# Five-hop graph kernel: last filter weight product fed from the split ring, reordered tile turns, smaller parameter load and finer adjacency loads

A Trainium2 kernel in raw Bass, reviewed for correctness before it was run.

## The reference

~~~python
import numpy as np
import jax
import jax.numpy as jnp
def _softmax(x, axis=-1):
    return jax.nn.softmax(x, axis=axis)
def _gelu(x):
    return jax.nn.gelu(x, approximate=True)
def _silu(x):
    return jax.nn.silu(x)
def _sigmoid(x):
    return jax.nn.sigmoid(x)
def _layernorm(x, axis=-1, eps=1e-05):
    m = jnp.mean(x, axis=axis, keepdims=True)
    v = jnp.var(x, axis=axis, keepdims=True)
    return (x - m) / jnp.sqrt(v + eps)
def _scatter_add(tgt, idx, src, axis=0):
    return tgt.at[idx].add(src)
def _segment_sum(src, seg, n):
    return jax.ops.segment_sum(src, seg, n)
kernel_name = 'mk_adj_resnorm_d2_adj_r2_2b12ed'
def setup_inputs(seed: int=0):
    np.random.seed(seed)
    _w = jnp.asarray
    def _rec_inputs():
        import jax
        import jax.numpy as jnp
        _gk = jax.random.key(seed)
        x = -0.000929 + 1 * jax.random.normal(jax.random.fold_in(_gk, 1), (2048, 128), jnp.float32)
        _w = (1.0 + jnp.arange(2048, dtype=jnp.float32)) ** (-0.5)
        _w = _w / _w.mean()
        _pij = jnp.clip(0.000976562 * _w[:, None] * _w[None, :], 0.0, 1.0)
        _a = jax.random.uniform(jax.random.fold_in(_gk, 2), (2048, 2048)) < _pij
        _a = jnp.logical_or(_a, jnp.eye(2048, dtype=bool))
        _af = _a.astype(jnp.float32)
        _af = _af * jax.random.uniform(jax.random.fold_in(_gk, 3), (2048, 2048), jnp.float32, 0.05, 1)
        adj = _af
        return (x, adj)
    x, adj = _rec_inputs()
    def _L0_gnn_setup():
        import jax, jax.numpy as jnp
        import numpy as np
        N = 4096
        D = 128
        key = jax.random.key(seed)
        kx, ka, kw1, kw2 = jax.random.split(key, 4)
        x = jax.random.normal(kx, (N, D), dtype=jnp.float32)
        A = jax.random.uniform(ka, (N, N), dtype=jnp.float32)
        s = 0.05
        W1 = jax.random.normal(kw1, (D, D), dtype=jnp.float32) * s
        b1 = jnp.zeros((D,), dtype=jnp.float32)
        W2 = jax.random.normal(kw2, (D, D), dtype=jnp.float32) * s
        b2 = jnp.zeros((D,), dtype=jnp.float32)
        return {'x': x, 'A': A, 'W1': W1, 'b1': b1, 'W2': W2, 'b2': b2}
    _L0_gnn_all = _L0_gnn_setup()
    _L0_gnn_in = {k: v for k, v in _L0_gnn_all.items() if k in ('W1', 'b1', 'W2', 'b2')}
    del _L0_gnn_all
    def _L1_gnn_setup():
        import jax, jax.numpy as jnp
        import numpy as np
        N = 4096
        F_IN = 128
        FILTERS = 128
        EDGE_PROB = 0.004
        key = jax.random.key(seed)
        k_x, k_a, k_w1, k_w2, k_w3 = jax.random.split(key, 5)
        x = jax.random.normal(k_x, (N, F_IN), dtype=jnp.float32)
        A = (jax.random.uniform(k_a, (N, N)) < EDGE_PROB).astype(jnp.float32)
        scale = 1.0 / np.sqrt(F_IN)
        W1 = jax.random.normal(k_w1, (F_IN, FILTERS), dtype=jnp.float32) * scale
        W2 = jax.random.normal(k_w2, (F_IN, FILTERS), dtype=jnp.float32) * scale
        W3 = jax.random.normal(k_w3, (F_IN, FILTERS), dtype=jnp.float32) * scale
        return {'x': x, 'A': A, 'W1': W1, 'W2': W2, 'W3': W3}
    _L1_gnn_all = _L1_gnn_setup()
    _L1_gnn_in = {k: v for k, v in _L1_gnn_all.items() if k in ('W1', 'W2', 'W3')}
    del _L1_gnn_all
    return {'x': x, 'adj': adj, 'L0_gnn_W1': _L0_gnn_in['W1'], 'L0_gnn_b1': _L0_gnn_in['b1'], 'L0_gnn_W2': _L0_gnn_in['W2'], 'L0_gnn_b2': _L0_gnn_in['b2'], 'L1_gnn_W1': _L1_gnn_in['W1'], 'L1_gnn_W2': _L1_gnn_in['W2'], 'L1_gnn_W3': _L1_gnn_in['W3']}
def reference(x, adj, L0_gnn_W1, L0_gnn_b1, L0_gnn_W2, L0_gnn_b2, L1_gnn_W1, L1_gnn_W2, L1_gnn_W3):
    import jax
    import jax.numpy as jnp
    def _L0_gnn_ref(x, A, W1, b1, W2, b2):
        import jax, jax.numpy as jnp
        import numpy as np
        N = 4096
        D = 128
        h = jax.nn.relu(jnp.matmul(A, jnp.matmul(x, W1)) + b1)
        h = jax.nn.relu(jnp.matmul(A, jnp.matmul(h, W2)) + b2)
        return h
    def _L1_gnn_ref(x, A, W1, W2, W3):
        import jax, jax.numpy as jnp
        import numpy as np
        N = 4096
        F_IN = 128
        FILTERS = 128
        EDGE_PROB = 0.004
        A2 = A @ A
        A3 = A2 @ A
        f1 = A @ x @ W1
        f2 = A2 @ x @ W2
        f3 = A3 @ x @ W3
        return (f1 + f2 + f3) / 3.0
    x = _layernorm(x + _L0_gnn_ref(x, adj, L0_gnn_W1, L0_gnn_b1, L0_gnn_W2, L0_gnn_b2), axis=-1)
    x = _layernorm(x + _L1_gnn_ref(x, adj, L1_gnn_W1, L1_gnn_W2, L1_gnn_W3), axis=-1)
    return x
_drawn_inputs = setup_inputs
def setup_inputs(seed=0):
    import zlib
    import numpy as np
    out = dict(_drawn_inputs(seed))
    spreads = {'L0_gnn_b1': (0.0, 0.1), 'L0_gnn_b2': (0.0, 0.1)}
    factors = {}
    for name, (base, spread) in spreads.items():
        noise = np.random.default_rng([zlib.crc32(name.encode()), seed]).standard_normal(out[name].shape)
        drawn = base * np.exp(spread * noise) if base else spread * noise
        out[name] = jnp.asarray(drawn.astype(out[name].dtype))
    for name, factor in factors.items():
        out[name] = (out[name] * factor).astype(out[name].dtype)
    return out
~~~

## The kernel before

This version passed the check below.

~~~python
from contextlib import ExitStack
import concourse.bass as bass
from concourse import mybir
P = 128
N = 2048
D = 128
TILES = N // P
CHUNK = 512
CHUNKS = N // CHUNK
TPC = CHUNK // P
GROUPS = 4
STREAMED = TILES // GROUPS - 1
BLOCKS = GROUPS * STREAMED
RING = 4
HOPS = 5
NORMED = (1, 4)
HALVES = 2
EPS = 1e-5
WIDE = TILES
LIFTS = {0: 0, 2: 1, 3: 2}
X_GROUPS = ((0, 1), (1, 4), (4, 8), (8, 12), (12, 16))
WARM = 9
FIRST = 3
IN_FLIGHT = 16
F32 = mybir.dt.float32
F32R = mybir.dt.float32r
ALU = mybir.AluOpType
ACT = mybir.ActivationFunctionType
W2, B1, B2 = 0, D, D + 1
V3 = B2 + 1
PARAMS = V3 + D
TURNS = {0: ((0, 4), (1, 4)) * 4,
         1: ((0, 12), (1, 4), (0, 4), (1, 12)),
         2: ((0, 8), (1, 8), (0, 4), (1, 4), (0, 4), (1, 4))}
WIDE_AFTER = {(0, 1): 8, (2, 0): 9, (2, 1): 11}
def tile_order(hop):
    order, done = [], [0] * CHUNKS
    for c, count in TURNS.get(hop, ((0, TILES), (1, TILES))) + ((2, TILES), (3, TILES)):
        order += [(hop, c, done[c] + t) for t in range(count)]
        done[c] += count
    return order
def all_steps():
    order = [step for hop in range(HOPS) for step in tile_order(hop)]
    after = {order.index((hop, c, TILES - 1)) + WIDE_AFTER.get((hop, c), 5): (hop, c, WIDE)
             for hop in LIFTS for c in range(CHUNKS)}
    steps = []
    for at, step in enumerate(order):
        steps.append(step)
        if at in after:
            steps.append(after[at])
    return steps
STEPS = all_steps()
def streamed(k):
    return k % (STREAMED + 1) != STREAMED
def end_of(hop, c):
    return STEPS.index((hop, c, TILES - 1)) + 1
def post_step(hop, c):
    if hop == 0:
        return STEPS.index((hop, c, WIDE)) + 4
    return end_of(hop, c) + (8 if (hop, c) == (2, 1) else 4)
BEFORE = [0]
for _, _, _k in STEPS:
    BEFORE.append(BEFORE[-1] + streamed(_k))
ITEMS = BEFORE[-1]
CLOSE = {"stats": (1, 3), "moments": (2, 4), "apply": (4, 5, 7, 8), "high": 9, "low": 10}
WIDELY = {"stats": (2, 6), "moments": (4, 8), "apply": (7, 8, 10, 11), "high": 12, "low": 14}
OVERHANG = 12
LIFT_PARTS = {(0, 2, 0): 1, (1, 2, 0): 2}
def item_of(hop, c):
    return BEFORE[STEPS.index((hop, c, WIDE))]
def evacuations(n):
    return [(hop, c) for hop in range(HOPS) for c in range(CHUNKS) if (hop, c) != (HOPS - 1, CHUNKS - 1)
            and (item_of(hop, c) + 1 if hop == 0 else BEFORE[end_of(hop, c)]) + RING == n]
def norm_plan(hop, c):
    return CLOSE if hop == HOPS - 1 or c == CHUNKS - 1 else WIDELY
def norms(n, part, at=None):
    return [(hop, c) for later in range(OVERHANG + RING) for hop, c in posts(n, later) if hop in NORMED
            and later == (norm_plan(hop, c)[part] if at is None else norm_plan(hop, c)[part][at])]
def posts(n, later):
    return [(hop, c) for hop in range(HOPS) for c in range(CHUNKS)
            if (hop, c) != (HOPS - 1, CHUNKS - 1) and BEFORE[post_step(hop, c)] + RING + later == n]
def graph_layers(nc: bass.Bass, a_t, x_rows, params, lifts, out_rows):
    with ExitStack() as ctx:
        place = [1152]
        def sb(name, shape, dt=F32):
            at = place[0]
            size = 4
            for n in shape[1:]:
                size *= n
            place[0] += (size + 31) // 32 * 32
            return nc.alloc_sbuf_tensor_at(name, shape, dt, offset=at)
        def psum(name, shape, dt=F32):
            return ctx.enter_context(nc.psum_tensor(name, shape, dt))
        def sem(name):
            return ctx.enter_context(nc.semaphore(name))
        adj = sb("adj", [P, CHUNKS, BLOCKS, CHUNK])
        resident_high = sb("resident_high", [P, CHUNKS, GROUPS, CHUNK], F32R)
        resident_raw = nc.alloc_sbuf_tensor_at("resident_raw", [P, CHUNKS, GROUPS, CHUNK], F32, offset=place[0])
        resident_low = sb("resident_low", [P, CHUNKS, GROUPS, CHUNK], F32R)
        ring_high = sb("ring_high", [P, RING, CHUNK], F32R)
        ring_low = sb("ring_low", [P, RING, CHUNK], F32R)
        operand_high = sb("operand_high", [P, 2, TILES, D], F32R)
        operand_low = sb("operand_low", [P, 2, TILES, D], F32R)
        nodes = sb("nodes", [P, TILES, D])
        chunk_t = sb("chunk_t", [P, CHUNK])
        par = sb("par", [P, PARAMS])
        lift_high = sb("lift_high", [P, len(LIFTS), D], F32R)
        lift_raw = nc.alloc_sbuf_tensor_at("lift_raw", [P, len(LIFTS), D], F32, offset=place[0])
        lift_low = sb("lift_low", [P, len(LIFTS), D], F32R)
        ident = sb("ident", [P, P])
        stats = sb("stats", [P, TPC, 6])
        moments = sb("moments", [P, TPC, 2])
        variance = sb("variance", [P, TPC])
        neg_mean = sb("neg_mean", [P, TPC])
        exponent = sb("exponent", [P, TPC])
        rstd = sb("rstd", [P, TPC])
        shift = sb("shift", [P, TPC])
        filters = psum("filters", [P, CHUNKS, CHUNK])
        pair = psum("pair", [P, 2, CHUNK])
        turned = psum("turned", [P, TPC, D])
        weighted = psum("weighted", [P, TPC, D])
        adj_in = [[sem(f"adj_in{c}_{n}") for n in range(BLOCKS)] for c in range(CHUNKS)]
        resident_in = [[sem(f"resident_in{c}_{j}") for j in range(GROUPS)] for c in range(CHUNKS)]
        x_in = [sem(f"x_in{g}") for g in range(len(X_GROUPS))]
        layer_0_in = sem("layer_0_in")
        lifts_in = sem("lifts_in")
        layer_1_in = sem("layer_1_in")
        warm_ready = sem("warm_ready")
        ident_zero = sem("ident_zero")
        ident_ready = sem("ident_ready")
        high_ready = sem("high_ready")
        low_ready = sem("low_ready")
        high_used = sem("high_used")
        low_used = sem("low_used")
        resident_high_ready = sem("resident_high_ready")
        resident_low_ready = sem("resident_low_ready")
        lift_high_ready = sem("lift_high_ready")
        lift_low_ready = sem("lift_low_ready")
        chunk_summed = sem("chunk_summed")
        chunk_evacuated = sem("chunk_evacuated")
        post_multiplied = sem("post_multiplied")
        operand_high_ready = sem("operand_high_ready")
        operand_low_ready = sem("operand_low_ready")
        residual_added = sem("residual_added")
        stats_ready = sem("stats_ready")
        moments_ready = sem("moments_ready")
        mean_ready = sem("mean_ready")
        variance_ready = sem("variance_ready")
        exponent_ready = sem("exponent_ready")
        rstd_ready = sem("rstd_ready")
        shift_ready = sem("shift_ready")
        normalised = sem("normalised")
        last_normalised = sem("last_normalised")
        out_stored = sem("out_stored")
        block = ctx.enter_context(nc.Block())
        half_tiles = TPC // HALVES
        last_hop_groups = [slice(c * TPC, (c + 1) * TPC) for c in range(CHUNKS - 1)]
        last_hop_groups += [slice(t, t + half_tiles) for t in range(TILES - TPC, TILES, half_tiles)]
        last_banks = [weighted, turned]
        halves = [slice(h * half_tiles, (h + 1) * half_tiles) for h in range(HALVES)]
        whole_groups = len(NORMED) * CHUNKS - 1
        def sums_of(hop, c):
            if hop in (0, 1, 4):
                return filters[:, c, :]
            if hop == 2:
                return filters[:, 3, :] if c == 2 else pair[:, c % 3, :]
            return pair[:, (c + 1) % 2, :]
        def operands(hop, c):
            return len(X_GROUPS) + hop * CHUNKS + c + 1
        def residuals(hop, c):
            return NORMED.index(hop) * CHUNKS + c + 1
        def half_of(hop, c, half):
            return (residuals(hop, c) - 1) * HALVES + half
        def alone(c, k):
            return c < 2 and k < 2 * TPC
        def arrival(c, k):
            j, i = k // (STREAMED + 1), k % (STREAMED + 1)
            if i == STREAMED:
                return resident_in[c][j]
            return adj_in[c][j * STREAMED + (i if alone(c, k) else 0)]
        def residents(c, k):
            order = tile_order(0)
            return sum(not streamed(tile) for _, _, tile in order[:order.index((0, c, k)) + 1])
        def sets(hop):
            return 1 if hop == 0 else 2
        def lift_set(n):
            return slice(0, 1) if n == 1 else slice(1, len(LIFTS))
        @block.sync
        def _(sp):
            def load(c, k):
                j, i = k // (STREAMED + 1), k % (STREAMED + 1)
                if i == STREAMED:
                    sp.dma_start(resident_raw[:, c, j, :], a_t[c, :, k, :]).then_inc(arrival(c, k), 16)
                elif alone(c, k):
                    sp.dma_start(adj[:, c, j * STREAMED + i, :], a_t[c, :, k, :]).then_inc(arrival(c, k), 16)
                elif i == 0:
                    group = slice(j * STREAMED, (j + 1) * STREAMED)
                    sp.dma_start(adj[:, c, group, :], a_t[c, :, k:k + STREAMED, :]).then_inc(arrival(c, k), 16)
            def load_x(g):
                part = slice(*X_GROUPS[g])
                sp.dma_start(nodes[:, part, :], x_rows[:, part, :]).then_inc(x_in[g], 16)
            load_x(0)
            load_x(1)
            tiles = [(c, k) for hop, c, k in tile_order(0)]
            for n, (c, k) in enumerate(tiles):
                if n < FIRST:
                    continue
                for g, (first, _) in enumerate(X_GROUPS):
                    if g > 1 and (c, k) == (0, first):
                        load_x(g)
                if n >= IN_FLIGHT:
                    sp.wait_ge(arrival(*tiles[n - IN_FLIGHT]), 16)
                load(c, k)
                if n == 24:
                    sp.dma_start(lift_raw[:, lift_set(1), :], lifts[:, lift_set(1), :]).then_inc(lifts_in, 16)
                    sp.dma_start(par[:, W2:V3], params[:, W2:V3]).then_inc(layer_0_in, 16)
            sp.dma_start(lift_raw[:, lift_set(2), :], lifts[:, lift_set(2), :]).then_inc(lifts_in, 16)
            sp.dma_start(par[:, V3:], params[:, V3:]).then_inc(layer_1_in, 16)
            for n, tiles in enumerate(last_hop_groups):
                if n < CHUNKS - 1:
                    sp.wait_ge(normalised, (CHUNKS + n + 1) * TPC)
                else:
                    sp.wait_ge(last_normalised, n - CHUNKS + 2)
                sp.dma_start(out_rows[:, tiles, :], nodes[:, tiles, :]).then_inc(out_stored, 16)
            sp.wait_ge(out_stored, 16 * len(last_hop_groups))
        @block.gpsimd
        def _(pool):
            nc.gpsimd.memset(ident[:], 0.0).then_inc(ident_zero, 1)
            pool.wait_ge(ident_zero, 1)
            nc.gpsimd.affine_select(out=ident[:], in_=ident[:], compare_op=ALU.not_equal, fill=1.0, base=0,
                                    pattern=[[-1, P]], channel_multiplier=1).then_inc(ident_ready, 1)
            nc.gpsimd.memset(exponent[:], -0.5).then_inc(exponent_ready, 1)
            pool.wait_ge(exponent_ready, 1)
            for m in range((whole_groups + 1) * HALVES):
                n, half = m // HALVES, m % HALVES
                part = halves[half]
                if n:
                    pool.wait_ge(normalised, (n - 1) * TPC + (half + 1) * half_tiles)
                pool.wait_ge(variance_ready, m + 1)
                nc.gpsimd.tensor_tensor(rstd[:, part], variance[:, part], exponent[:, part], ALU.pow
                                        ).then_inc(rstd_ready, 1)
                if n < whole_groups:
                    pool.wait_ge(rstd_ready, m + 1)
                    pool.wait_ge(mean_ready, m + 1)
                    nc.gpsimd.tensor_tensor(shift[:, part], neg_mean[:, part], rstd[:, part], ALU.mult
                                            ).then_inc(shift_ready, 1)
        @block.tensor
        def _(pe):
            def bank_free(hop, c):
                if hop in (0, 2, 3) and c > 0:
                    pe.wait_ge(operand_low_ready, operands(hop, c - 1))
                elif hop in NORMED and c > 0:
                    pe.wait_ge(residual_added, residuals(hop, c - 1))
                elif hop == 2:
                    pe.wait_ge(residual_added, CHUNKS)
            def post(hop, c):
                pe.wait_ge(chunk_evacuated, hop * CHUNKS + c + 1)
                if (hop, c) == (1, 0):
                    pe.wait_ge(ident_ready, 1)
                elif (hop, c) == (3, 0):
                    pe.wait_ge(layer_1_in, 16)
                elif (hop, c) == (0, 0):
                    pe.wait_ge(layer_0_in, 16)
                bank_free(hop, c)
                for t in range(TPC):
                    tile = chunk_t[:, t * P:(t + 1) * P]
                    if hop in (0, 3):
                        w = V3 if hop else W2
                        last = nc.tensor.matmul(weighted[:, t, :], tile, par[:, w:w + D], start=True, stop=True)
                    else:
                        last = nc.tensor.transpose(turned[:, t, :], tile, ident[:])
                last.then_inc(post_multiplied, 1)
            def tile_products(hop, c, k, n):
                j, i = k // (STREAMED + 1), k % (STREAMED + 1)
                if k == WIDE:
                    bank = filters[:, c, :] if hop else pair[:, c % 2, :]
                    y_high, y_low = lift_high[:, LIFTS[hop], :], lift_low[:, LIFTS[hop], :]
                    first, last = hop < 3, hop == 0
                    if c == 0 and hop < 3:
                        pe.wait_ge(lift_low_ready, sets(hop))
                else:
                    bank = sums_of(hop, c)
                    y_high, y_low = operand_high[:, hop % 2, k, :], operand_low[:, hop % 2, k, :]
                    first, last = k == 0 and hop != 4, k == TILES - 1
                if i < STREAMED:
                    a_high, a_low = ring_high[:, n % RING, :], ring_low[:, n % RING, :]
                    pe.wait_ge(high_ready, n + 1)
                else:
                    a_high, a_low = resident_high[:, c, j, :], resident_low[:, c, j, :]
                    if hop == 0:
                        pe.wait_ge(resident_high_ready, residents(c, k))
                nc.tensor.matmul(bank, y_low, a_high, start=first, stop=False)
                used = nc.tensor.matmul(bank, y_high, a_high, start=False, stop=False)
                if i < STREAMED:
                    used.then_inc(high_used, 1)
                    pe.wait_ge(low_ready, n + 1)
                elif hop == 0:
                    pe.wait_ge(resident_low_ready, residents(c, k))
                used = nc.tensor.matmul(bank, y_high, a_low, start=False, stop=last)
                if i < STREAMED:
                    used.then_inc(low_used, 1)
                if k == TILES - 1:
                    used.then_inc(chunk_summed, 1)
            def warm():
                nc.tensor.matmul(turned[:, 0, :], chunk_t[:, 0:P], chunk_t[:, 0:P], start=True, stop=True)
            pe.wait_ge(warm_ready, 1)
            for _ in range(WARM):
                warm()
            n = 0
            for at, (hop, c, k) in enumerate(STEPS):
                for h in range(HOPS):
                    for chunk in range(CHUNKS):
                        if (h, chunk) != (HOPS - 1, CHUNKS - 1) and post_step(h, chunk) == at:
                            post(h, chunk)
                if hop == 0 and c == 0:
                    for g, (first, _) in enumerate(X_GROUPS):
                        if first == k:
                            pe.wait_ge(operand_low_ready, g + 1)
                elif c == 0 and k % TPC == 0 and k != WIDE:
                    pe.wait_ge(operand_low_ready, operands(hop - 1, k // TPC))
                tile_products(hop, c, k, n)
                n += streamed(k)
                if at < FIRST:
                    warm()
            pe.wait_ge(residual_added, residuals(HOPS - 1, CHUNKS - 2))
            for half in range(HALVES):
                bank = last_banks[half]
                tiles = last_hop_groups[CHUNKS - 1 + half]
                nc.tensor.matmul(bank[:, 0:half_tiles, :], ident[:], nodes[:, tiles, :], start=True, stop=False)
                pe.wait_ge(chunk_evacuated, HOPS * CHUNKS + half)
                for t in range(half_tiles):
                    k = half * half_tiles + t
                    last = nc.tensor.matmul(bank[:, t, :], chunk_t[:, k * P:(k + 1) * P], ident[:],
                                            start=False, stop=(t == half_tiles - 1))
                last.then_inc(post_multiplied, 1)
        @block.scalar
        def _(act):
            def evacuate(hop, c):
                if hop == 0:
                    act.wait_ge(low_used, item_of(hop, c) + 1)
                else:
                    act.wait_ge(chunk_summed, hop * CHUNKS + c + 1)
                if hop or c:
                    act.wait_ge(post_multiplied, hop * CHUNKS + c)
                if hop < 2:
                    if (hop, c) == (0, 0):
                        act.wait_ge(layer_0_in, 16)
                    b = B2 if hop else B1
                    source = sums_of(hop, c) if hop else pair[:, c % 2, :]
                    nc.scalar.activation(chunk_t[:], source, ACT.Relu, bias=par[:, b:b + 1]).then_inc(chunk_evacuated, 1)
                elif hop < 4:
                    nc.scalar.activation(chunk_t[:], sums_of(hop, c), ACT.Copy).then_inc(chunk_evacuated, 1)
                else:
                    nc.scalar.activation(chunk_t[:], sums_of(hop, c), ACT.Copy, scale=1.0 / 3.0
                                         ).then_inc(chunk_evacuated, 1)
            def operand_tiles(hop, c):
                part = slice(c * TPC, (c + 1) * TPC)
                if hop == 1:
                    act.wait_ge(normalised, (c + 1) * TPC)
                    source = nodes[:, part, :]
                else:
                    act.wait_ge(post_multiplied, hop * CHUNKS + c + 1)
                    source = turned[:] if hop == 2 else weighted[:]
                nc.scalar.activation(operand_high[:, (hop + 1) % 2, part, :], source, ACT.Copy
                                     ).then_inc(operand_high_ready, 1)
            def x_tiles(g):
                part = slice(*X_GROUPS[g])
                act.wait_ge(x_in[g], 16)
                nc.scalar.activation(operand_high[:, 0, part, :], nodes[:, part, :], ACT.Copy
                                     ).then_inc(operand_high_ready, 1)
            def lift_part(n):
                act.wait_ge(lifts_in, 16 * n)
                nc.scalar.activation(lift_high[:, lift_set(n), :], lift_raw[:, lift_set(n), :], ACT.Copy
                                     ).then_inc(lift_high_ready, 1)
            def norm_apply(hop, c, t):
                tile = nodes[:, c * TPC + t, :]
                if t % half_tiles == 0:
                    act.wait_ge(shift_ready, half_of(hop, c, t // half_tiles) + 1)
                nc.scalar.activation(tile, tile, ACT.Identity, bias=shift[:, t:t + 1], scale=rstd[:, t:t + 1]
                                     ).then_inc(normalised, 1)
            def visits(n):
                for hop, c in evacuations(n):
                    evacuate(hop, c)
                for hop, c in posts(n, 0):
                    if hop in (0, 2, 3):
                        operand_tiles(hop, c)
                for t in range(TPC):
                    for hop, c in norms(n, "apply", t):
                        norm_apply(hop, c, t)
                for hop, c in norms(n, "high"):
                    if hop == 1:
                        operand_tiles(hop, c)
            for k in range(FIRST):
                act.dma_start(adj[:, 0, k, :], a_t[0, :, k, :]).then_inc(adj_in[0][k], 16)
            n = 0
            for hop, c, k in STEPS:
                j, i = k // (STREAMED + 1), k % (STREAMED + 1)
                if hop == 0 and c == 0:
                    for g, (first, _) in enumerate(X_GROUPS):
                        if first == k:
                            x_tiles(g)
                if (hop, c, k) in LIFT_PARTS:
                    lift_part(LIFT_PARTS[hop, c, k])
                if i < STREAMED:
                    visits(n)
                    if n >= RING:
                        act.wait_ge(high_used, n - RING + 1)
                        act.wait_ge(low_ready, n - RING + 1)
                    if k == WIDE:
                        act.wait_ge(chunk_summed, hop * CHUNKS + c + 1)
                        source = sums_of(hop, c)
                    else:
                        if hop == 0:
                            act.wait_ge(arrival(c, k), 16)
                        source = adj[:, c, j * STREAMED + i, :]
                    nc.scalar.activation(ring_high[:, n % RING, :], source, ACT.Copy).then_inc(high_ready, 1)
                    n += 1
                elif hop == 0:
                    act.wait_ge(arrival(c, k), 16)
                    nc.scalar.activation(resident_high[:, c, j, :], resident_raw[:, c, j, :], ACT.Copy
                                         ).then_inc(resident_high_ready, 1)
            for n in range(ITEMS, ITEMS + OVERHANG):
                visits(n)
            act.wait_ge(chunk_summed, HOPS * CHUNKS)
            act.wait_ge(post_multiplied, HOPS * CHUNKS - 1)
            for half in range(HALVES):
                part = slice(half * half_tiles * P, (half + 1) * half_tiles * P)
                nc.scalar.activation(chunk_t[:, part], filters[:, CHUNKS - 1, part], ACT.Copy, scale=1.0 / 3.0
                                     ).then_inc(chunk_evacuated, 1)
        @block.vector
        def _(dve):
            def residual(hop, c):
                group = nodes[:, c * TPC:(c + 1) * TPC, :]
                dve.wait_ge(post_multiplied, hop * CHUNKS + c + 1)
                if (hop, c) == (4, 0):
                    dve.wait_ge(normalised, CHUNKS * TPC)
                nc.vector.tensor_tensor(group, turned[:], group, ALU.add).then_inc(residual_added, 1)
            def norm_stats(hop, c, half, rows):
                for t in range(half_tiles):
                    last = nc.vector.bn_stats(stats[:, half * half_tiles + t, :], rows[:, t, :])
                last.then_inc(stats_ready, 1)
            def norm_moments(hop, c, half):
                m = half_of(hop, c, half)
                part = halves[half]
                dve.wait_ge(stats_ready, m + 1)
                for t in range(half_tiles):
                    t += half * half_tiles
                    last = nc.vector.bn_aggr(moments[:, t, :], stats[:, t, :])
                last.then_inc(moments_ready, 1)
                dve.wait_ge(moments_ready, m + 1)
                if m >= HALVES:
                    dve.wait_ge(shift_ready, m - HALVES + 1)
                nc.vector.tensor_scalar(variance[:, part], moments[:, part, 1], EPS, None, ALU.add
                                        ).then_inc(variance_ready, 1)
            def norm_mean(half):
                part = halves[half]
                nc.vector.tensor_scalar(neg_mean[:, part], moments[:, part, 0], -1.0, None, ALU.mult
                                        ).then_inc(mean_ready, 1)
            def operand_tiles(hop, c):
                part = slice(c * TPC, (c + 1) * TPC)
                dve.wait_ge(operand_high_ready, operands(hop, c))
                high, low = operand_high[:, (hop + 1) % 2, part, :], operand_low[:, (hop + 1) % 2, part, :]
                source = {1: nodes[:, part, :], 2: turned[:]}.get(hop, weighted[:])
                nc.vector.tensor_tensor(low, source, high.bitcast(F32), ALU.subtract).then_inc(operand_low_ready, 1)
            def x_tiles(g):
                part = slice(*X_GROUPS[g])
                dve.wait_ge(operand_high_ready, g + 1)
                nc.vector.tensor_tensor(operand_low[:, 0, part, :], nodes[:, part, :],
                                        operand_high[:, 0, part, :].bitcast(F32), ALU.subtract
                                        ).then_inc(operand_low_ready, 1)
            def lift_part(n):
                dve.wait_ge(lift_high_ready, n)
                nc.vector.tensor_tensor(lift_low[:, lift_set(n), :], lift_raw[:, lift_set(n), :],
                                        lift_high[:, lift_set(n), :].bitcast(F32), ALU.subtract
                                        ).then_inc(lift_low_ready, 1)
            def visits(n):
                for hop, c in posts(n, 0):
                    if hop in NORMED:
                        residual(hop, c)
                for hop, c in posts(n, 1):
                    if hop in (0, 2, 3):
                        operand_tiles(hop, c)
                for half in range(HALVES):
                    for hop, c in norms(n, "stats", half):
                        first = c * TPC + half * half_tiles
                        dve.wait_ge(residual_added, residuals(hop, c))
                        norm_stats(hop, c, half, nodes[:, first:first + half_tiles, :])
                    for hop, c in norms(n, "moments", half):
                        norm_moments(hop, c, half)
                        norm_mean(half)
                for hop, c in norms(n, "low"):
                    if hop == 1:
                        operand_tiles(hop, c)
            nc.vector.memset(chunk_t[:, 0:P], 0.0).then_inc(warm_ready, 1)
            n = 0
            for hop, c, k in STEPS:
                j, i = k // (STREAMED + 1), k % (STREAMED + 1)
                if hop == 0 and c == 0:
                    for g, (first, _) in enumerate(X_GROUPS):
                        if first == k:
                            x_tiles(g)
                if (hop, c, k) in LIFT_PARTS:
                    lift_part(LIFT_PARTS[hop, c, k])
                if i < STREAMED:
                    visits(n)
                    if n >= RING:
                        dve.wait_ge(low_used, n - RING + 1)
                    dve.wait_ge(high_ready, n + 1)
                    source = sums_of(hop, c) if k == WIDE else adj[:, c, j * STREAMED + i, :]
                    nc.vector.tensor_tensor(ring_low[:, n % RING, :], source, ring_high[:, n % RING, :].bitcast(F32),
                                            ALU.subtract).then_inc(low_ready, 1)
                    n += 1
                elif hop == 0:
                    dve.wait_ge(resident_high_ready, residents(c, k))
                    nc.vector.tensor_tensor(resident_low[:, c, j, :], resident_raw[:, c, j, :],
                                            resident_high[:, c, j, :].bitcast(F32), ALU.subtract
                                            ).then_inc(resident_low_ready, 1)
            for n in range(ITEMS, ITEMS + OVERHANG):
                visits(n)
            hop, c = HOPS - 1, CHUNKS - 1
            for half in range(HALVES):
                dve.wait_ge(post_multiplied, HOPS * CHUNKS + half)
                norm_stats(hop, c, half, last_banks[half])
                norm_moments(hop, c, half)
            for half in range(HALVES):
                first = c * TPC + half * half_tiles
                dve.wait_ge(rstd_ready, half_of(hop, c, half) + 1)
                for t in range(half_tiles):
                    at = half * half_tiles + t
                    last = nc.vector.tensor_scalar(nodes[:, first + t, :], last_banks[half][:, t, :],
                                                   moments[:, at, 0:1], rstd[:, at:at + 1], ALU.subtract, ALU.mult)
                last.then_inc(last_normalised, 1)
def kernel(x, adj, L0_gnn_W1, L0_gnn_b1, L0_gnn_W2, L0_gnn_b2, L1_gnn_W1, L1_gnn_W2, L1_gnn_W3):
    import numpy as np
    import concourse.bacc as bacc
    from concourse.bass_utils import run_bass_kernel_spmd
    x, adj = np.asarray(x), np.asarray(adj)
    arrays = {
        "a_t": adj.reshape(CHUNKS, CHUNK, TILES, P).transpose(0, 3, 2, 1),
        "x_rows": x.reshape(TILES, P, D).transpose(1, 0, 2),
        "params": np.concatenate([np.asarray(L0_gnn_W2), np.asarray(L0_gnn_b1)[:, None],
                                  np.asarray(L0_gnn_b2)[:, None], np.asarray(L1_gnn_W3)], axis=1),
        "lifts": np.stack([np.asarray(L0_gnn_W1), np.asarray(L1_gnn_W1), np.asarray(L1_gnn_W2)], axis=1),
    }
    arrays = {name: np.ascontiguousarray(a) for name, a in arrays.items()}
    nc = bacc.Bacc("TRN2", target_bir_lowering=False, num_devices=1, dynamic_dma_scratch_size=1024)
    ins = [nc.dram_tensor(name, a.shape, F32, kind="ExternalInput").ap() for name, a in arrays.items()]
    out_rows = nc.dram_tensor("out_rows", (P, TILES, D), F32, kind="ExternalOutput").ap()
    graph_layers(nc, *ins, out_rows)
    r = run_bass_kernel_spmd(nc, [arrays], core_ids=[0])
    return np.asarray(r.results[0]["out_rows"]).transpose(1, 0, 2).reshape(N, D)
~~~

## The change

The product with the third filter weight no longer goes through an evacuated fp32 chunk. `third_filter` multiplies the high and low ring slots that the hop 3 wide step already holds by a high/low split of W3, so the hop 3 evacuations disappear. W3 is loaded late into lift slot 0, once the first layer's weight there is finished with. Several turns in hops 1 and 2 take resident tiles first, so the tensor engine has work that needs no fresh ring slot. Chunks 0 and 1 now load every adjacency tile on its own semaphore.

~~~diff
--- before.py
+++ after.py
@@ -17,8 +17,9 @@
 HALVES = 2
 EPS = 1e-5
 WIDE = TILES
 LIFTS = {0: 0, 2: 1, 3: 2}
+LAST_LIFT = 0
 X_GROUPS = ((0, 1), (1, 4), (4, 8), (8, 12), (12, 16))
 WARM = 9
 FIRST = 3
 IN_FLIGHT = 16
@@ -26,20 +27,24 @@
 F32R = mybir.dt.float32r
 ALU = mybir.AluOpType
 ACT = mybir.ActivationFunctionType
 W2, B1, B2 = 0, D, D + 1
-V3 = B2 + 1
-PARAMS = V3 + D
-TURNS = {0: ((0, 4), (1, 4)) * 4,
-         1: ((0, 12), (1, 4), (0, 4), (1, 12)),
-         2: ((0, 8), (1, 8), (0, 4), (1, 4), (0, 4), (1, 4))}
+PARAMS = B2 + 1
+def streamed(k):
+    return k % (STREAMED + 1) != STREAMED
+def resident_first(tiles):
+    return sorted(tiles, key=lambda k: streamed(k) or k == TILES - 1)
+ALL = range(TILES)
+TURNS = {0: [(c, range(g, g + TPC)) for g in range(0, TILES, TPC) for c in (0, 1)] + [(2, ALL), (3, ALL)],
+         1: [(0, range(0, 12)), (1, range(0, 4)), (0, range(12, 16)), (1, resident_first(range(4, 16))),
+             (2, resident_first(ALL)), (3, resident_first(ALL))],
+         2: [(0, resident_first(range(0, 8))), (1, resident_first(range(0, 8))), (0, range(8, 12)), (1, range(8, 12)),
+             (0, range(12, 16)), (1, range(12, 16)), (2, ALL), (3, ALL)]}
 WIDE_AFTER = {(0, 1): 8, (2, 0): 9, (2, 1): 11}
 def tile_order(hop):
-    order, done = [], [0] * CHUNKS
-    for c, count in TURNS.get(hop, ((0, TILES), (1, TILES))) + ((2, TILES), (3, TILES)):
-        order += [(hop, c, done[c] + t) for t in range(count)]
-        done[c] += count
-    return order
+    return [(hop, c, k) for c, tiles in TURNS.get(hop, [(c, ALL) for c in range(CHUNKS)]) for k in tiles]
+def first_of(hop, c):
+    return next(k for _, chunk, k in tile_order(hop) if chunk == c)
 def all_steps():
     order = [step for hop in range(HOPS) for step in tile_order(hop)]
     after = {order.index((hop, c, TILES - 1)) + WIDE_AFTER.get((hop, c), 5): (hop, c, WIDE)
              for hop in LIFTS for c in range(CHUNKS)}
@@ -49,24 +54,22 @@
         if at in after:
             steps.append(after[at])
     return steps
 STEPS = all_steps()
-def streamed(k):
-    return k % (STREAMED + 1) != STREAMED
 def end_of(hop, c):
     return STEPS.index((hop, c, TILES - 1)) + 1
 def post_step(hop, c):
-    if hop == 0:
-        return STEPS.index((hop, c, WIDE)) + 4
+    if hop in (0, 3):
+        return STEPS.index((hop, c, WIDE)) + (4 if hop == 0 else 1)
     return end_of(hop, c) + (8 if (hop, c) == (2, 1) else 4)
 BEFORE = [0]
 for _, _, _k in STEPS:
     BEFORE.append(BEFORE[-1] + streamed(_k))
 ITEMS = BEFORE[-1]
 CLOSE = {"stats": (1, 3), "moments": (2, 4), "apply": (4, 5, 7, 8), "high": 9, "low": 10}
 WIDELY = {"stats": (2, 6), "moments": (4, 8), "apply": (7, 8, 10, 11), "high": 12, "low": 14}
 OVERHANG = 12
-LIFT_PARTS = {(0, 2, 0): 1, (1, 2, 0): 2}
+LIFT_PARTS = {(0, 2, 0): 1, (1, 2, 0): 2, (2, 2, 0): 3}
 def item_of(hop, c):
     return BEFORE[STEPS.index((hop, c, WIDE))]
 def evacuations(n):
     return [(hop, c) for hop in range(HOPS) for c in range(CHUNKS) if (hop, c) != (HOPS - 1, CHUNKS - 1)
@@ -123,9 +126,8 @@
         resident_in = [[sem(f"resident_in{c}_{j}") for j in range(GROUPS)] for c in range(CHUNKS)]
         x_in = [sem(f"x_in{g}") for g in range(len(X_GROUPS))]
         layer_0_in = sem("layer_0_in")
         lifts_in = sem("lifts_in")
-        layer_1_in = sem("layer_1_in")
         warm_ready = sem("warm_ready")
         ident_zero = sem("ident_zero")
         ident_ready = sem("ident_ready")
         high_ready = sem("high_ready")
@@ -171,9 +173,9 @@
             return NORMED.index(hop) * CHUNKS + c + 1
         def half_of(hop, c, half):
             return (residuals(hop, c) - 1) * HALVES + half
         def alone(c, k):
-            return c < 2 and k < 2 * TPC
+            return c < 2
         def arrival(c, k):
             j, i = k // (STREAMED + 1), k % (STREAMED + 1)
             if i == STREAMED:
                 return resident_in[c][j]
@@ -181,11 +183,11 @@
         def residents(c, k):
             order = tile_order(0)
             return sum(not streamed(tile) for _, _, tile in order[:order.index((0, c, k)) + 1])
         def sets(hop):
-            return 1 if hop == 0 else 2
+            return {0: 1, 2: 2, 3: 3}[hop]
         def lift_set(n):
-            return slice(0, 1) if n == 1 else slice(1, len(LIFTS))
+            return slice(1, len(LIFTS)) if n == 2 else slice(0, 1)
         @block.sync
         def _(sp):
             def load(c, k):
                 j, i = k // (STREAMED + 1), k % (STREAMED + 1)
@@ -212,11 +214,12 @@
                     sp.wait_ge(arrival(*tiles[n - IN_FLIGHT]), 16)
                 load(c, k)
                 if n == 24:
                     sp.dma_start(lift_raw[:, lift_set(1), :], lifts[:, lift_set(1), :]).then_inc(lifts_in, 16)
-                    sp.dma_start(par[:, W2:V3], params[:, W2:V3]).then_inc(layer_0_in, 16)
+                    sp.dma_start(par[:], params[:]).then_inc(layer_0_in, 16)
             sp.dma_start(lift_raw[:, lift_set(2), :], lifts[:, lift_set(2), :]).then_inc(lifts_in, 16)
-            sp.dma_start(par[:, V3:], params[:, V3:]).then_inc(layer_1_in, 16)
+            sp.wait_ge(post_multiplied, CHUNKS)
+            sp.dma_start(lift_raw[:, lift_set(3), :], lifts[:, len(LIFTS):, :]).then_inc(lifts_in, 16)
             for n, tiles in enumerate(last_hop_groups):
                 if n < CHUNKS - 1:
                     sp.wait_ge(normalised, (CHUNKS + n + 1) * TPC)
                 else:
@@ -253,43 +256,53 @@
                     pe.wait_ge(residual_added, residuals(hop, c - 1))
                 elif hop == 2:
                     pe.wait_ge(residual_added, CHUNKS)
             def post(hop, c):
-                pe.wait_ge(chunk_evacuated, hop * CHUNKS + c + 1)
+                pe.wait_ge(chunk_evacuated, (hop - (hop > 3)) * CHUNKS + c + 1)
                 if (hop, c) == (1, 0):
                     pe.wait_ge(ident_ready, 1)
-                elif (hop, c) == (3, 0):
-                    pe.wait_ge(layer_1_in, 16)
                 elif (hop, c) == (0, 0):
                     pe.wait_ge(layer_0_in, 16)
                 bank_free(hop, c)
                 for t in range(TPC):
                     tile = chunk_t[:, t * P:(t + 1) * P]
-                    if hop in (0, 3):
-                        w = V3 if hop else W2
-                        last = nc.tensor.matmul(weighted[:, t, :], tile, par[:, w:w + D], start=True, stop=True)
+                    if hop == 0:
+                        last = nc.tensor.matmul(weighted[:, t, :], tile, par[:, W2:W2 + D], start=True, stop=True)
                     else:
                         last = nc.tensor.transpose(turned[:, t, :], tile, ident[:])
+                last.then_inc(post_multiplied, 1)
+            def third_filter(c, n):
+                bank_free(3, c)
+                pe.wait_ge(low_ready, n + 1)
+                w_high, w_low = lift_high[:, LAST_LIFT, :], lift_low[:, LAST_LIFT, :]
+                for t in range(TPC):
+                    tile = slice(t * P, (t + 1) * P)
+                    z_high, z_low = ring_high[:, n % RING, tile], ring_low[:, n % RING, tile]
+                    nc.tensor.matmul(weighted[:, t, :], z_low, w_high, start=True, stop=False)
+                    nc.tensor.matmul(weighted[:, t, :], z_high, w_high, start=False, stop=False)
+                    last = nc.tensor.matmul(weighted[:, t, :], z_high, w_low, start=False, stop=True)
                 last.then_inc(post_multiplied, 1)
             def tile_products(hop, c, k, n):
                 j, i = k // (STREAMED + 1), k % (STREAMED + 1)
                 if k == WIDE:
                     bank = filters[:, c, :] if hop else pair[:, c % 2, :]
                     y_high, y_low = lift_high[:, LIFTS[hop], :], lift_low[:, LIFTS[hop], :]
                     first, last = hop < 3, hop == 0
-                    if c == 0 and hop < 3:
+                    if c == 0:
                         pe.wait_ge(lift_low_ready, sets(hop))
                 else:
                     bank = sums_of(hop, c)
                     y_high, y_low = operand_high[:, hop % 2, k, :], operand_low[:, hop % 2, k, :]
-                    first, last = k == 0 and hop != 4, k == TILES - 1
+                    first, last = k == first_of(hop, c) and hop != 4, k == TILES - 1
                 if i < STREAMED:
                     a_high, a_low = ring_high[:, n % RING, :], ring_low[:, n % RING, :]
                     pe.wait_ge(high_ready, n + 1)
                 else:
                     a_high, a_low = resident_high[:, c, j, :], resident_low[:, c, j, :]
                     if hop == 0:
                         pe.wait_ge(resident_high_ready, residents(c, k))
+                if hop == 3 and k == WIDE:
+                    third_filter(c, n)
                 nc.tensor.matmul(bank, y_low, a_high, start=first, stop=False)
                 used = nc.tensor.matmul(bank, y_high, a_high, start=False, stop=False)
                 if i < STREAMED:
                     used.then_inc(high_used, 1)
@@ -306,18 +319,20 @@
             pe.wait_ge(warm_ready, 1)
             for _ in range(WARM):
                 warm()
             n = 0
+            known = [0] * HOPS
             for at, (hop, c, k) in enumerate(STEPS):
                 for h in range(HOPS):
                     for chunk in range(CHUNKS):
-                        if (h, chunk) != (HOPS - 1, CHUNKS - 1) and post_step(h, chunk) == at:
+                        if h != 3 and (h, chunk) != (HOPS - 1, CHUNKS - 1) and post_step(h, chunk) == at:
                             post(h, chunk)
-                if hop == 0 and c == 0:
+                if hop == 0 and c == 0 and k != WIDE:
                     for g, (first, _) in enumerate(X_GROUPS):
                         if first == k:
                             pe.wait_ge(operand_low_ready, g + 1)
-                elif c == 0 and k % TPC == 0 and k != WIDE:
+                elif k != WIDE and k // TPC >= known[hop]:
+                    known[hop] = k // TPC + 1
                     pe.wait_ge(operand_low_ready, operands(hop - 1, k // TPC))
                 tile_products(hop, c, k, n)
                 n += streamed(k)
                 if at < FIRST:
@@ -326,9 +341,9 @@
             for half in range(HALVES):
                 bank = last_banks[half]
                 tiles = last_hop_groups[CHUNKS - 1 + half]
                 nc.tensor.matmul(bank[:, 0:half_tiles, :], ident[:], nodes[:, tiles, :], start=True, stop=False)
-                pe.wait_ge(chunk_evacuated, HOPS * CHUNKS + half)
+                pe.wait_ge(chunk_evacuated, (HOPS - 1) * CHUNKS + half)
                 for t in range(half_tiles):
                     k = half * half_tiles + t
                     last = nc.tensor.matmul(bank[:, t, :], chunk_t[:, k * P:(k + 1) * P], ident[:],
                                             start=False, stop=(t == half_tiles - 1))
@@ -379,9 +394,10 @@
                 nc.scalar.activation(tile, tile, ACT.Identity, bias=shift[:, t:t + 1], scale=rstd[:, t:t + 1]
                                      ).then_inc(normalised, 1)
             def visits(n):
                 for hop, c in evacuations(n):
-                    evacuate(hop, c)
+                    if hop != 3:
+                        evacuate(hop, c)
                 for hop, c in posts(n, 0):
                     if hop in (0, 2, 3):
                         operand_tiles(hop, c)
                 for t in range(TPC):
@@ -538,10 +554,11 @@
     arrays = {
         "a_t": adj.reshape(CHUNKS, CHUNK, TILES, P).transpose(0, 3, 2, 1),
         "x_rows": x.reshape(TILES, P, D).transpose(1, 0, 2),
         "params": np.concatenate([np.asarray(L0_gnn_W2), np.asarray(L0_gnn_b1)[:, None],
-                                  np.asarray(L0_gnn_b2)[:, None], np.asarray(L1_gnn_W3)], axis=1),
-        "lifts": np.stack([np.asarray(L0_gnn_W1), np.asarray(L1_gnn_W1), np.asarray(L1_gnn_W2)], axis=1),
+                                  np.asarray(L0_gnn_b2)[:, None]], axis=1),
+        "lifts": np.stack([np.asarray(L0_gnn_W1), np.asarray(L1_gnn_W1), np.asarray(L1_gnn_W2),
+                            np.asarray(L1_gnn_W3)], axis=1),
     }
     arrays = {name: np.ascontiguousarray(a) for name, a in arrays.items()}
     nc = bacc.Bacc("TRN2", target_bir_lowering=False, num_devices=1, dynamic_dma_scratch_size=1024)
     ins = [nc.dram_tensor(name, a.shape, F32, kind="ExternalInput").ap() for name, a in arrays.items()]
~~~

## The check

The check is the build for the chip, then a run in the instruction-level simulator with its race detector on. The run must end, and the outputs must be finite and agree with the reference within bounds. The ways it can end:

A. it passes
B. a data race: two accesses to the same memory (SBUF, PSUM or DRAM) that nothing orders, a PSUM bank conflict among them
C. a semaphore race: a wait that different increments can meet, or an increment or clear that is not ordered with a wait and can change what the wait sees
D. deadlock or hang: instructions wait on each other for ever, whether the build finds the cycle, the simulator stops, or the run times out
E. NaN or inf turns up in an output or on the way
F. wrong values: finite, but they differ from the reference by more than the check allows
G. a read of memory that was never written or still holds another tile's data, or an access out of bounds
H. the build refuses the kernel: no space, an operand or instruction that the hardware rules do not allow, or a check of the builder such as low-precision accumulation
I. the chip stops the program with an error

## The review, before the run

**Lift slot 0.** `lift_raw` and `lift_low` share an address, because `lift_raw` takes `place[0]` just before `lift_low` does. The third lift DMA therefore overwrites what the hop 0 wide products read.
- It sits behind `sp.wait_ge(post_multiplied, CHUNKS)`. The fourth increment is post(0,3) at step 76; wide(0,3) is step 72 on the same in-order engine.
- The earlier ACT and DVE reads of the raw slot precede `lift_low_ready` 1, which wide(0,0) waited for.
- The rewrite of `lift_high` at (2,2,0) follows ACT's hop 1 waits on `post_multiplied`.
- PE waits for `lift_low_ready` 3 at wide(3,0), before `third_filter`. Safe.

**`lifts_in`: the place of least trust.** Three SP DMAs add 16 each.
- The wait for 48 needs all three and is exact.
- The wait for 32 at (1,2,0), step 103, comes after DMA 3 may have been issued at about step 76. SP never waited for DMA 2, so DMAs 1 and 3 could supply 32 in principle. The Trainium skill's "DMA: Bandwidth & Descriptors" warns of exactly this sharing.
- The passing version shared the semaphore too, between DMA 1 and DMA 2 on the same queue. DMA 2 is also issued long before post(0,3). A detector that accepted the old pair should accept this one, unless it looks only at increments seen so far.

**Counts.**
- `chunk_evacuated`: 12 after hop 2 and none in hop 3. Hop 4 waits `(hop - (hop > 3)) * CHUNKS + c + 1` = 13..15, and the halves wait for 16 and 17. Exact.
- `post_multiplied`: `third_filter` gives 13..16 at steps 221, 238, 255 and 272. That lies between post(2,3) at 203 and post(4,0) at 288.
- `chunk_summed`: k=15 stays last in every turn, since `resident_first` keys `k == TILES - 1` as late.

**Resident-first starts.** A resident first tile takes no ring wait, so bank reuse has to be ordered elsewhere.
- `filters[2]` and `filters[3]` in hop 1: PE waited for both ring halves in wide(0,2) and wide(0,3).
- `pair` in hop 2: post(0,2) and post(0,3) waited for the evacuations.
- `first_of` puts the start flag on k=3 where that tile leads.
- Hop 2 needs operands(1,0) and operands(1,1) for k=3 and k=7; `known` waits for both. For hop 0, c=1, `operands(-1, q)` is q+2, the right x group.

**Deadlock by item count, relative to hop 1's start.**
- Chunk ends fall at 16, 25, 37 and 49; PE posts at 18, 26, 38 and 51; evacuations at 20, 29, 41 and 53. Each evacuation needs only items PE has already consumed.
- Low operands (1,0..3) come at 36, 44, 56 and 65. PE asks for them after 49, 49, 61 and 67 items, and DVE may run four items ahead.
- Normalisation of (1,0) and (1,1) is now 8 items apart. The moments of half 1 and the next residual share visit 30, and that residual needs only post(1,1) at 26.
- Wide(3,3) is item n: ACT writes high at n+5, DVE low at n+6. PE asks for it at hop 4 k=12, which is item n+6, and its wait precedes that item. It closes.

**`third_filter`.**
- It reads ring slots before `high_used` and `low_used` are signalled, after waits on both ready semaphores.
- `weighted` is protected by `bank_free(3, c)`; for c=0, PE already waited for operands(0,3) in hop 1.
- Four start flags in one bank run one after another. By the skill's "PSUM — Partial Sum Buffer" a start clears bits, not data, so finished columns survive.
- The math is (A²x)ᵀ tiles times W3, [D, nodes] by [D, D]. The three-term split matches the other lifts.

**Rest.** `lifts` is [128, 4, 128] and `lifts[:, 3:, :]` fits slot 0. `par` is 130 wide and loaded whole; no `V3` or `layer_1_in` remains. Every `alone` tile has its own `adj_in` entry. SBUF use shrinks.

Chances: A 0.66, B 0.06, C 0.14, D 0.04, E 0.01, F 0.04, G 0.01, H 0.03, I 0.01.

Forecast: A.

## The result

The version failed with a semaphore race.

~~~text
SemaphoreRace: Activation (I-2358) waits for semaphore $170 lifts_in >= 32, which can be met by SP (I-174) (incremented it to 32) and also by SP (I-176) (incremented it to 48): on hardware the wait may pass after either.
~~~

## The repair

A later version passed the same check. Against the failing version:

~~~diff
--- before.py
+++ after.py
@@ -126,7 +126,7 @@
         resident_in = [[sem(f"resident_in{c}_{j}") for j in range(GROUPS)] for c in range(CHUNKS)]
         x_in = [sem(f"x_in{g}") for g in range(len(X_GROUPS))]
         layer_0_in = sem("layer_0_in")
-        lifts_in = sem("lifts_in")
+        lifts_in = [sem(f"lifts_in{n}") for n in range(3)]
         warm_ready = sem("warm_ready")
         ident_zero = sem("ident_zero")
         ident_ready = sem("ident_ready")
@@ -214,11 +214,11 @@
                     sp.wait_ge(arrival(*tiles[n - IN_FLIGHT]), 16)
                 load(c, k)
                 if n == 24:
-                    sp.dma_start(lift_raw[:, lift_set(1), :], lifts[:, lift_set(1), :]).then_inc(lifts_in, 16)
+                    sp.dma_start(lift_raw[:, lift_set(1), :], lifts[:, lift_set(1), :]).then_inc(lifts_in[0], 16)
                     sp.dma_start(par[:], params[:]).then_inc(layer_0_in, 16)
-            sp.dma_start(lift_raw[:, lift_set(2), :], lifts[:, lift_set(2), :]).then_inc(lifts_in, 16)
+            sp.dma_start(lift_raw[:, lift_set(2), :], lifts[:, lift_set(2), :]).then_inc(lifts_in[1], 16)
             sp.wait_ge(post_multiplied, CHUNKS)
-            sp.dma_start(lift_raw[:, lift_set(3), :], lifts[:, len(LIFTS):, :]).then_inc(lifts_in, 16)
+            sp.dma_start(lift_raw[:, lift_set(3), :], lifts[:, len(LIFTS):, :]).then_inc(lifts_in[2], 16)
             for n, tiles in enumerate(last_hop_groups):
                 if n < CHUNKS - 1:
                     sp.wait_ge(normalised, (CHUNKS + n + 1) * TPC)
@@ -384,7 +384,7 @@
                 nc.scalar.activation(operand_high[:, 0, part, :], nodes[:, part, :], ACT.Copy
                                      ).then_inc(operand_high_ready, 1)
             def lift_part(n):
-                act.wait_ge(lifts_in, 16 * n)
+                act.wait_ge(lifts_in[n - 1], 16)
                 nc.scalar.activation(lift_high[:, lift_set(n), :], lift_raw[:, lift_set(n), :], ACT.Copy
                                      ).then_inc(lift_high_ready, 1)
             def norm_apply(hop, c, t):
~~~

## Why

The fault lies in the count that three DMAs share. SP raises `lifts_in` by 16 three times: for lift set 1 at `n == 24`, for lift set 2 after the load loop, and for the new lift set 3. ACT waits with `act.wait_ge(lifts_in, 16 * n)`, so for 16, 32 and 48. The wait for 32 belongs to `lift_part(2)`, placed by `LIFT_PARTS` at `(1, 2, 0)`. The tool's two increments are the second DMA ("incremented it to 32") and the third ("incremented it to 48").

Between those two DMAs SP has only `sp.wait_ge(post_multiplied, CHUNKS)`. That counts four PE posts of hop 0, none of which needs lift set 2. SP does not wait for the second DMA to land, and it does not wait for ACT to pass 32. The wait protects lift slot 0 from being overwritten too early; it does not protect the semaphore's count.

Nor is ACT's wait placed before the release of the third DMA. `evacuate(1, 0)` waits for `post_multiplied` of `hop * CHUNKS + c`, which is 4, the very value that releases SP.

- Twenty tiles of hop 1 run up to `(1, 0, 15)`. Fifteen of them are streamed, and wide (0,3) adds one, so the chunk ends at item 16 of the hop.
- With `RING` added, the evacuation falls at item 20.
- Chunks 0 and 1 together give 24 streamed items and that wide step. The three resident tiles that lead chunk 2 add none, so `(1, 2, 0)` is item 25.

ACT therefore passes `post_multiplied` 4 before it waits for `lifts_in` 32. By then SP may have issued the third DMA. The wait may pass after either increment, which is what the message says.

The wait for 48 is exact, since it needs all three increments. The wait for 16 shared its semaphore with the second DMA too, in the version that passed. ACT meets that wait at `(0, 2, 0)`, which is tile 32 of hop 0's order. SP issues the second DMA only after tile 47 has arrived, because the last trip waits for `tiles[n - IN_FLIGHT]` with n = 63. The runs do not settle why the earlier pair was accepted.

The repair makes `lifts_in` a list of three semaphores. Each DMA increments its own, and ACT waits with `act.wait_ge(lifts_in[n - 1], 16)`. Each wait can then be met only by the DMA whose bytes it guards. This is a cure, not a silenced check: waiting for 16 on the second semaphore needs the full completion of lift set 2. Every changed line of the repair belongs to this.

The `post_multiplied` wait stays and still keeps the third load off slot 0 until hop 0 is done with it. `third_filter` is the reason the third load exists, but its own code is not at fault. The resident-first turns, the `chunk_evacuated` counts, the smaller `par` load and the adjacency loads are not needed to explain the message. The repair leaves all of these as they were, and that version passed.

## On a chip

It can do harm, though the window looks narrow. The Trainium skill's "DMA: Bandwidth & Descriptors" says that early engine completions of a later DMA can fill the count on a shared semaphore. `lifts_in` could then reach 32 with part of lift set 2 not landed, and ACT could copy whatever lift slots 1 and 2 held before in place of the filter weights, with no error; no chip run is shown.

## The review in hindsight

The review named the cause and chose another letter. It called `lifts_in` "the place of least trust" and wrote that "DMAs 1 and 3 could supply 32 in principle", yet gave C only 0.14.

The step that went wrong is "A detector that accepted the old pair should accept this one, unless it looks only at increments seen so far." It took the two pairs as equal. The code suggests that they differ. ACT meets its wait for 16 at tile 32 of hop 0, while SP holds the second DMA back until tile 47 has arrived. ACT meets its wait for 32 after `evacuate(1, 0)`, which waits for the same `post_multiplied` count of 4 that releases the third DMA. So here the later increment may already have happened when ACT waits.

The review had the numbers at hand: it put the third DMA at about step 76 and the wait at step 103. It also leaned on "DMA 2 is also issued long before post(0,3)". Issue is not completion, and no wait on SP turns the one into the other.

The rest of its findings, on lift slot reuse, counts, resident-first starts and the ring, are consistent with the repaired version passing.

## What to carry to other kernels

When a change adds another DMA to a semaphore that already counts DMAs, list every wait on it and ask whether the new increment can come before that wait has passed. For a wait below the final total, check whether the later DMA is held until that wait has passed or until every earlier DMA on the semaphore has landed; a wait that protects the buffer from being overwritten need do neither. Give each DMA in flight its own semaphore, unless every wait on a shared one needs all of the increments. That an earlier pair on the same semaphore passed the check does not show that the new one will.
